# A change to a kernel

A Trainium2 kernel in Tile for eight cores. Each change is traced through the code before it is run; then its result is given, and at the end why.

## The inputs

From the reference program:

~~~python
kernel_name = 'mk_adaln_d1_jaxref_r4_b8a0bd'
~~~

The reference program's inputs, by name, type and shape, before any split over the cores:

~~~text
L0_attn_hidden_states: bfloat16 [32, 512, 256]
L0_attn_Wq: bfloat16 [256, 256]
L0_attn_bq: bfloat16 [256]
L0_attn_Wk: bfloat16 [256, 256]
L0_attn_bk: bfloat16 [256]
L0_attn_Wv: bfloat16 [256, 256]
L0_attn_bv: bfloat16 [256]
L0_attn_Wo: bfloat16 [256, 256]
L0_attn_bo: bfloat16 [256]
L0_attn_rel_bias: bfloat16 [32, 16]
L0_ffn_w_gate: bfloat16 [704, 256]
L0_ffn_w_up: bfloat16 [704, 256]
L0_ffn_w_down: bfloat16 [256, 704]
L0_c: bfloat16 [32, 256]
L0_wmod: bfloat16 [256, 1536]
~~~

## The kernel

This version passes the check below. Parts that the changes do not touch are left out, as marked.

~~~python
from contextlib import ExitStack
import ml_dtypes
import numpy as np
import concourse.bass as bass
import concourse.tile as tile
from concourse import mybir
F32 = mybir.dt.float32
F16 = mybir.dt.float16
BF16 = mybir.dt.bfloat16
I32 = mybir.dt.int32
U16 = mybir.dt.uint16
ALU = mybir.AluOpType
ACTF = mybir.ActivationFunctionType
AX = mybir.AxisListType
S = 512
D = 256
NH = 16
HD = 16
FI = 704
NB = 4
TT = 4
IB = FI // 16
NG = 16
NGU = FI // 8
NDN = D // 8
SLOT = 4 * NGU + 6 * NDN
BTW = 160
SHIFT = 3.0
WIN = 40.0
PENV = 2.0
ATT = 10.0
HALVES = ()
def input_shard_spec():
    ax = ("core_a", "core_b", "hbm")
    return {
        "L0_attn_hidden_states": (ax, None, None),
        "L0_c": (ax, None),
        "L0_ffn_w_gate": (ax, None),
        "L0_ffn_w_up": (ax, None),
        "L0_ffn_w_down": (ax, None),
    }
def _buckets(rp):
    rp = np.maximum(rp, 0)
    rf = np.maximum(rp, 1).astype(np.float32)
    large = 16 + (np.log(rf / np.float32(16)) / np.float32(np.log(4.0)) * np.float32(16)).astype(np.int32)
    return np.where(rp < 16, rp, np.minimum(large, 31))
def _constants():
    onehot = np.zeros((32, 192), np.float32)
    onehot[_buckets(np.arange(192) - 63), np.arange(192)] = 1.0
    lj = np.zeros((32, NG, NG), np.float32)
    for j in range(NG - 1):
        for i in range(NG):
            if j == 14:
                if i <= 11:
                    lj[31, j, i] = 1.0
            elif j < i:
                lj[0, j, i] = 1.0
            elif j > i + 2:
                lj[31, j, i] = 1.0
    c32 = np.concatenate([onehot, lj.reshape(32, NG * NG)], 1)
    ident = np.eye(128, dtype=np.float32)
    flip = np.concatenate([np.eye(32, dtype=np.float32)[::-1]] * 4, 0)
    c128 = np.concatenate([ident, flip], 1)
    ind = np.zeros((2, 17, 512), np.float32)
    for j in range(NG):
        ind[:, j, 32 * j : 32 * j + 32] = 1.0
    ind[0, 16] = 0.25
    ind[1, 16] = 1.0
    auq = np.zeros((NG, NH, 32), np.float32)
    sel = np.zeros((NH, NH, 32), np.float32)
    for j in range(NG):
        auq[j, :, 16 + min(j, 14)] = 1.0
    for h in range(NH):
        sel[h, h, 31] = 1.0
    auk = np.zeros((1, NH, 32), np.float32)
    auk[0, :, 31] = 1.0
    nmask = np.array([[0.0], [-1.0]], np.float32)
    bf = ml_dtypes.bfloat16
    return (
        c32.astype(bf),
        c128.astype(bf),
        ind.astype(bf),
        auq.reshape(NG, 512).astype(bf),
        sel.reshape(NH, 512).astype(bf),
        auk.reshape(1, 512).astype(bf),
        nmask,
    )
class _Buf:
    def __init__(self, kind):
        self.kind, self.slot, self.left, self.t = kind, None, 0, None
class _Plan:
    TICK, COLS = 3.4133, 3060
    def __init__(self, slots, filler):
        self.ops, self.last_w, self.readers, self.slots, self.filler = [], {}, {}, slots, filler
    def op(self, alts, t, r=(), w=(), lat=0.0, mode=None, xfer=None):
        o = {"alts": [a if len(a) == 4 else a + (0.0,) for a in alts], "t": t, "deps": set(), "lat": lat, "mode": mode, "xfer": xfer, "i": len(self.ops), "bufs": [], "done": None}
        for k in r:
            o["deps"].update(self.last_w.get(k, ()))
        for k in w:
            o["deps"].update(self.last_w.get(k, ()))
            o["deps"].update(self.readers.get(k, ()))
        for k in r:
            self.readers.setdefault(k, []).append(o["i"])
        for k in w:
            self.last_w[k] = [o["i"]]
            self.readers[k] = []
        for k in list(r) + list(w):
            b = k[0] if isinstance(k, tuple) else k
            if isinstance(b, _Buf) and b not in o["bufs"]:
                o["bufs"].append(b)
                b.left += 1
        self.ops.append(o)
        return o
    def run(self):
        ops = self.ops
        free = {k: [(0.0, i) for i in range(n)] for k, n in self.slots.items()}
        eng = {}
        users = [[] for _ in ops]
        need = [0] * len(ops)
        for o in ops:
            o["deps"].discard(o["i"])
            need[o["i"]] = len(o["deps"])
            for d in o["deps"]:
                users[d].append(o["i"])
            for e, *_ in o["alts"]:
                eng.setdefault(e, 0.0)
        ready = {o["i"] for o in ops if not need[o["i"]]}
        pe_mode = None
        seq = []
        seq_all = []
        fill = []
        now = 0.0
        dma = 0.0
        cols = {}
        self.fills = 0
        def cyc(t):
            k = int(t / self.TICK)
            if cols.get(k - 1, 0) < self.COLS:
                return 1 / 1200.0
            return 1 / 1950.0 if cols.get(k - 2, 0) >= self.COLS else 1 / 2400.0
        def pe_time(a, t):
            c = cyc(t)
            fixed, par, ns = a
            return fixed + sum(max(0.026, n * c + 0.0025) for n in ns) / par, sum(ns) * (1.0 if par == 1 else 0.0625)
        def count(t, d, n):
            while n > 0:
                k = int(t / self.TICK)
                e = (k + 1) * self.TICK
                if t + d <= e + 1e-9:
                    cols[k] = cols.get(k, 0) + n
                    return
                m = n * (e - t) / d
                cols[k] = cols.get(k, 0) + m
                n -= m
                d -= e - t
                t = e + 1e-9
        def when(o, e):
            t = 0.0
            for d in o["deps"]:
                p = ops[d]
                t = max(t, p["done"] + p["lat"] + (0.07 if p["eng"] == e else 0.16))
            return t
        while len(seq) < len(ops):
            nxt = 1e18
            moved = False
            for e in eng:
                if eng[e] > now + 1e-9:
                    nxt = min(nxt, eng[e])
                    continue
                best = None
                for i in ready:
                    o = ops[i]
                    alt = [a for a in o["alts"] if a[0] == e]
                    if not alt:
                        continue
                    if "at" not in o:
                        o["at"] = {a[0]: when(o, a[0]) for a in o["alts"]}
                    st = o["at"][e]
                    if st > now + 1e-9:
                        nxt = min(nxt, st)
                        continue
                    if len(o["alts"]) > 1 and any(
                        max(eng[a[0]], now, o["at"][a[0]]) + a[1] + a[3] < now + alt[0][1] + alt[0][3] - 1e-9 for a in o["alts"] if a[0] != e
                    ):
                        continue
                    ok = True
                    want = {}
                    for b in o["bufs"]:
                        if b.slot is None:
                            want[b.kind] = want.get(b.kind, 0) + 1
                    for k, n in want.items():
                        av = [f for f in free[k] if f[0] <= now + 1e-9]
                        if len(av) < n:
                            ok = False
                            if len(free[k]) >= n:
                                nxt = min(nxt, sorted(f[0] for f in free[k])[n - 1])
                    if not ok:
                        continue
                    if best is None or (o["t"], i) < (best[0]["t"], best[0]["i"]):
                        best = (o, alt[0])
                if best is None:
                    if e == "T" and now > 3.0:
                        k = int(now / self.TICK)
                        fk = next((q for q in self.filler[0] if any(f[0] <= now + 1e-9 for f in free[q])), None)
                        if fk and cols.get(k, 0) < self.COLS * 1.08 and len(seq) < len(ops):
                            free[fk].sort()
                            sl = free[fk].pop(0)[1]
                            d = 0.003 + 512 * cyc(now) + (0.11 if pe_mode else 0.0)
                            pe_mode = None
                            count(now, d, 512)
                            eng[e] = now + d
                            free[fk].append((now, sl))
                            fill.append((len(seq), fk, sl))
                            seq_all.append((None, lambda fk=fk, sl=sl: self.filler[1](fk, sl)))
                            self.fills += 1
                            nxt = min(nxt, eng[e])
                    continue
                o, a = best
                for b in o["bufs"]:
                    if b.slot is None:
                        free[b.kind].sort()
                        b.slot = free[b.kind].pop(0)[1]
                dur = a[1]
                if e == "T":
                    dur, n = pe_time(a[1], now)
                    if o["mode"] != pe_mode:
                        dur += 0.11
                    pe_mode = o["mode"]
                    count(now, dur, n)
                o["eng"], o["start"], o["done"] = e, now, now + dur
                eng[e] = now + dur
                if o["xfer"] is not None:
# ... lines 233 to 255 left out
def kernel(tc, ins, outs):
# ... lines 257 to 259 left out
    V, G, A, T, SY = nc.vector, nc.gpsimd, nc.scalar, nc.tensor, nc.sync
# ... lines 261 to 297 left out
    def v_(n, m=1.0):
        return 0.065 + n * 0.00104 / m
    def a_(n, ap=0):
        return 0.055 + n * 0.000833 + 0.093 * ap
    def g_(n):
        return 0.1 + n * 0.0022
    def p_(*ns):
        return (0.0, 1, ns)
    def one(e, d, f):
        return [(e, d, f)]
    with ExitStack() as es:
        cst = es.enter_context(tc.sbuf_pool(name="cst", bufs=1))
        dr = es.enter_context(tc.tile_pool(name="dr", bufs=1, space=bass.MemoryType.DRAM))
        psp = es.enter_context(tc.psum_pool(name="psp", bufs=1))
        def ctile(shape, dt, name):
            return cst.tile(shape, dt, name=name)
        real = {}
        for k, (n, shape, dt, ps) in kinds.items():
            real[k] = [(psp if ps else cst).tile(shape, dt, name=f"{k}_{i}") for i in range(n)]
        def R(b):
            return real[b.kind][b.slot]
# ... lines 319 to 322 left out
        def recip16(o, i):
            with nc.allow_low_precision(reason="the scaled hidden values are rounded to FP16 anyway"):
                V.reciprocal(o, i)
        def fill(k, i):
            T.matmul(real[k][i][:, 0:S], lhsT=zer[:, 0:128], rhs=zer[:], start=True, stop=True)
        def PG(b, dt, shape):
            ap = R(b)[0 : shape[0]]
            if dt == F16:
                ap = ap.bitcast(F16)
            n = int(np.prod(shape[1:]))
            ap = ap[:, 0:n]
            if len(shape) == 3:
                ap = ap.rearrange("p (a b) -> p a b", a=shape[1])
            elif len(shape) == 4:
                ap = ap.rearrange("p (a b c) -> p a b c", a=shape[1], b=shape[2])
            return ap
        def dma(e, t, o, i, w, r=(), kb=64):
            eng = {"SP": SY, "A": A, "G": G}[e]
            op(one(e, 0.06, lambda: eng.dma_start(out=o(), in_=i())), t, r=r, w=w, xfer=kb / 330.0)
# ... lines 342 to 361 left out
        def ld(e, t, dst, src, key, kb=64, r=()):
            dma(e, t, lambda: dst, lambda: src, [key], r=r, kb=kb)
        def xload(b, t):
            ld("SP", t, x_sb[b][:], x_in[b].rearrange("(t p) d -> p t d", p=128), f"x{b}", 256)
# ... lines 366 to 410 left out
        def f():
            pt = PG(b1, F16, [128, 2, NB])
            for c in range(2):
                T.transpose(pt[:, c, :], sil[:, 128 * c : 128 * c + 128], ident_h[0:NB, 0:NB])
# ... lines 415 to 417 left out
        def f():
            pt = PG(b2_, F32, [128, 4, NB])
            for k in range(4):
                for c in range(2):
                    T.matmul(pt[:, k, :], lhsT=wmod[:, c, 128 * k : 128 * k + 128], rhs=silT[:, c, :], start=c == 0, stop=c == 1)
        op(one("T", p_(*[4] * 8), f), 0, ["silT", "wmodT"], [b2_])
        def f():
            pt = PG(b2_, F32, [128, 4, NB])
            V.tensor_copy(modT[:, 0:2, :], pt[:, 0:2, :])
            V.tensor_scalar(modT[:, 2:4, :], pt[:, 2:4, :], 1.0, None, ALU.add)
# ... lines 428 to 444 left out
        trow_d = dr.tile([16, 192], BF16, name="trow_d")
# ... lines 446 to 453 left out
        def f():
            V.tensor_scalar(trow_b[:], PG(b3_, F32, [16, 192]), 8.0, None, ALU.mult)
# ... lines 456 to 470 left out
        def f():
            pt = PG(b4_, F32, [16, NG, NH])
            for j in range(NG):
                T.matmul(pt[:, j, :], lhsT=c32[:, 192 + NG * j : 192 + NG * j + NG], rhs=relb[:], start=True, stop=True)
# ... lines 475 to 500 left out
        def f():
            V.tensor_scalar(nsh[:, 0:64], pm[0][:, 64:], -1.0, -SHIFT, ALU.mult, ALU.add)
            V.tensor_scalar(nsh[:, 64:], pm[0][:, 127:128].to_broadcast([16, S - 64]), -1.0, -SHIFT, ALU.mult, ALU.add)
# ... lines 504 to 507 left out
            def f(g=g, b=b):
                T.matmul(PG(b, F32, [128, S]), lhsT=augq[:, 4 * g : 4 * g + 4, :], rhs=indq[:], start=True, stop=False)
                T.matmul(PG(b, F32, [128, S]), lhsT=selq[:, 4 * g : 4 * g + 4, :], rhs=nsh[:], start=False, stop=True)
# ... lines 511 to 516 left out
        mrow_d = dr.tile([NB, 4 * D], F32, name="mrow_d")
        for half in range(2):
            b = _Buf("g")
            def f(half=half, b=b):
                pt = PG(b, F32, [NB, 512])
                for c in range(2):
                    T.matmul(pt, lhsT=silT[:, c, :], rhs=wmod[:, c, 512 + 512 * half : 1024 + 512 * half], start=c == 0, stop=c == 1)
            op(one("T", p_(512, 512), f), 14, ["silT", "wmodR"], [b, (bmr, 2 * half), (bmr, 2 * half + 1)])
            op(
                one("A", a_(512), lambda half=half, b=b: A.activation(mrow()[:, 2 * half : 2 * half + 2, :], PG(b, F32, [NB, 2, D]), ACTF.Copy)),
                14,
                [b],
                [(bmr, 2 * half), (bmr, 2 * half + 1)],
            )
        op(one("V", 0.2, lambda: V.tensor_scalar(mrow()[:, 2, :], mrow()[:, 2, :], 1.0, None, ALU.add)), 14, [], [(bmr, 2)])
        for k in (0, 3):
            gt = lambda k=k: mrow()[:, k, :]
            def f(gt=gt):
                V.tensor_scalar(msg(), gt(), 0.0, 2.0, ALU.is_ge, ALU.mult)
                V.scalar_tensor_tensor(mmg(), gt(), -1.0, gt(), ALU.mult, ALU.max)
                V.tensor_scalar(mmg(), mmg(), 0.25, None, ALU.max)
                V.scalar_tensor_tensor(gt(), msg(), -1.0, mmg(), ALU.add, ALU.mult)
# ... lines 539 to 556 left out
        def f():
            for c in range(2):
                T.matmul(PG(b5_, F32, [2, D]), lhsT=bvT2[:, c, :], rhs=wq_r["Wo"][:, c, :], start=c == 0, stop=c == 1)
# ... lines 560 to 592 left out
            def f(b=b, q=q):
                for c in range(2):
                    T.transpose(PG(b, F16, [128, 2, NGU])[:, c, :], q()[:, 128 * c : 128 * c + 128], ident_h[0:NGU, 0:NGU])
# ... lines 596 to 615 left out
        def f():
            pt = PG(b6_, F16, [128, 6, NDN])
            for c in range(6):
                n = min(128, FI - 128 * c)
                T.transpose(pt[0:n, c, :], q()[:, 128 * c : 128 * c + n], ident_h[0:NDN, 0:NDN])
        op(one("T", p_(*[32] * 6), f), 28, [bq, "ident_h"], [b6_])
        def f():
            pt = PG(b6_, F16, [128, 6 * NDN])
            V.tensor_copy(wmine[:, 4 * NGU : 4 * NGU + 5 * NDN], pt[:, 0 : 5 * NDN])
            V.tensor_copy(wmine[0:64, 4 * NGU + 5 * NDN :], pt[0:64, 5 * NDN :])
        op(one("V", 0.3, f), 28, [b6_], [("wmine", 2)])
        every = [dr.tile([8, 128, TT * D], BF16, name=f"every{b}") for b in range(NB - 1)]
        ev3 = [dr.tile([8, 128, 2 * D], BF16, name="ev30"), ctile([128, 8, 2 * D], BF16, "ev31")]
# ... lines 629 to 637 left out
        def f():
            cc.remote_dma_broadcast_einops(wall[:], wmine[:], remote_sem=cc.sems[0], repeat="R p f -> S p R f")
            cc.wait_inc(cc.sems[0], 16, acquire=[wall[:]])
        op(one("G", 1.2, f), 28, [("wmine", k) for k in range(4)], ["wall"], lat=6.0)
        QT = [[ctile([128, S], F16, f"QT{i}{g}") for g in range(4)] for i in range(2)]
        KT = [[ctile([128, S], F16, f"KT{i}{g}") for g in range(4)] for i in range(2)]
        VA = [[ctile([128, 2, NH, 17], F16, f"VA{i}{t}") for t in range(2)] for i in range(2)]
# ... lines 645 to 664 left out
        def qkv(b):
# ... lines 666 to 702 left out
                def f(c=c, bp=bp):
                    for t in range(TT):
                        T.transpose(PG(bp, F16, [128, S])[:, 128 * t : 128 * t + 128], R(bh[t])[:, 128 * c : 128 * c + 128], ident_h[:])
# ... lines 706 to 728 left out
            for g in range(4):
                tg = t0 + 2 + 5 * g if b else 0.0 + 3 * g
                bp = _Buf("g")
                def f(g=g, bp=bp):
                    pt = PG(bp, F32, [128, S])
                    for c in range(2):
                        T.matmul(pt, lhsT=wkp[:, c, 4 * g : 4 * g + 4, :], rhs=hT(c), start=c == 0, stop=False)
                    T.matmul(pt, lhsT=augk[:, 4 * g : 4 * g + 4, :], rhs=indk[:], start=False, stop=True)
# ... lines 737 to 747 left out
                def f(g=g, bq=bq):
                    for c in range(2):
                        T.matmul(PG(bq, F32, [128, S]), lhsT=wqp[:, c, 4 * g : 4 * g + 4, :], rhs=hT(c), start=c == 0, stop=c == 1)
# ... lines 751 to 757 left out
                if g == 0:
                    for t2 in range(2):
                        bv = _Buf("g")
                        def f(t2=t2, bv=bv):
                            pt = PG(bv, F32, [128, 2, D])
                            for u in range(2):
                                t = 2 * t2 + u
                                for c in range(2):
                                    T.matmul(pt[:, u, :], lhsT=hT(c)[:, 128 * t : 128 * t + 128], rhs=wq_r["Wv"][:, c, :], start=c == 0, stop=c == 1)
# ... lines 767 to 787 left out
                        )
        def attn(b, ctx, half, t0, span):
            i = b % 2
            nq = S if half is None else S // 2
            qa = 0 if half is None else half * nq
            nk = S // nq
            tiles = range(TT) if half is None else range(2 * half, 2 * half + 2)
            nt = len(tiles)
            for g in range(4):
# ... lines 797 to 861 left out
                    def f(hh=hh, g=g, bP=bP, bc=bc):
                        pc = PG(bc, F32, [128, nt, 4 * 17])
                        for n in range(nt):
                            for kb in range(4):
                                T.matmul(
                                    pc[:, n, 17 * hh : 17 * hh + 17],
                                    lhsT=R(bP[kb // nk])[:, hh, nq * (kb % nk) + 128 * n : nq * (kb % nk) + 128 * n + 128],
                                    rhs=VA[i][kb // 2][:, kb % 2, 4 * g + hh, :],
                                    start=kb == 0,
                                    stop=kb == 3,
                                )
# ... lines 873 to 883 left out
                op(
                    one(
                        "V",
                        v_(64 * nt) + 0.06,
                        lambda rc=rc, pcv=pcv, g=g: V.tensor_tensor(
                            R(ctx[g // 2])[:, tiles[0] : tiles[0] + nt, 4 * (g % 2) : 4 * (g % 2) + 4, :],
                            pcv()[:, :, :, 0:16],
                            rc()[:, :, :, None].to_broadcast([128, nt, 4, HD]),
                            ALU.mult,
                        ),
                    ),
                    tg - 200,
                    ck + [br],
                    [(ctx[g // 2], g % 2, t // 2) for t in tiles[::2]],
                )
        def prep(b, t0):
            mb = modB[b]
            bwo, bof, boh, bwd = _Buf("wo"), _Buf("bof"), _Buf("boh"), _Buf("wd")
            tw = t0 - 20
            op(
                one("G", g_(512), lambda: G.tensor_tensor(R(bwo)[:], wq_r["Wo"][:], R(mb)[:, 0:1, :].to_broadcast([128, 2, D]), ALU.mult)),
                tw,
                ["Wo", mb],
                [bwo],
            )
            op(one("V", 0.33, lambda: V.tensor_tensor(R(bof)[:], bo2[:], R(mb)[0:2, 0, :], ALU.mult)), tw, ["bo2", mb], [bof])
            op(one("V", 0.2, lambda: V.tensor_copy(R(boh)[:], R(bof)[:])), tw, [bof], [boh])
            op(
                one("V", 0.33, lambda: V.scalar_tensor_tensor(R(boh)[:], R(boh)[:], nmask[:, 0:1], R(bof)[:], ALU.mult, ALU.add)),
                tw,
                [bof, "nmask"],
                [boh],
            )
            dn = wall[:, :, 4 * NGU :].rearrange("p r (c n) -> p c r n", c=6)
            for c in range(6):
                op(
                    one(
                        "G",
                        g_(256),
                        lambda c=c: G.tensor_tensor(
                            R(bwd)[:, c, :].rearrange("p (r n) -> p r n", r=8), dn[:, c], R(mb)[:, 3, :].rearrange("p (r n) -> p r n", r=8), ALU.mult
                        ),
                    ),
                    t0 - 3 + 2 * c,
                    ["wall", mb],
                    [(bwd, c)],
                )
            return bwo, boh, bwd
        def post(b, t2, ctx, w, t0, last):
            bwo, boh, bwd = w
            mb = modB[b]
            cbb, sbb = (lambda: R(mb)[:, 2, :]), (lambda: R(mb)[:, 1, :])
            if True:
                tp = t0
                bpc, ct = _Buf("g"), _Buf("cT")
                def f():
                    for c in range(2):
                        for u in range(2):
                            T.transpose(PG(bpc, F16, [128, 2, 2, 128])[:, c, u, :], R(ctx[c])[:, 2 * t2 + u], ident_h[:])
                op(one("T", p_(128, 128, 128, 128), f), tp, [(ctx[c], k, t2) for c in range(2) for k in range(2)] + ["ident_h"], [bpc, ct])
                op(one("V", v_(512, 2), lambda: V.tensor_copy(R(ct)[:], PG(bpc, F16, [128, 2, 2, 128]))), tp - 200, [bpc], [ct])
                bp, bx = _Buf("g"), _Buf("x1")
                def f(bp=bp):
                    pt = PG(bp, F32, [128, 2, D])
                    for u in range(2):
                        t = 2 * t2 + u
                        for c in range(2):
                            T.matmul(pt[:, u, :], lhsT=R(ct)[:, c, u, :], rhs=R(bwo)[:, c, :], start=c == 0, stop=False)
                        T.matmul(pt[:, u, :], lhsT=ones2[:], rhs=R(boh)[:], start=False, stop=False)
                        T.matmul(pt[:, u, :], lhsT=ident_b, rhs=x_sb[b][:, t, :], start=False, stop=True)
                op(one("T", p_(*[256] * 8), f), tp, [ct] + [bwo, boh, "ones2"] + ([("x0", 0), ("x0", 1)] if b == 0 else [f"x{b}"]), [bp, bx])
                op(
                    [("A", a_(512), lambda bp=bp, bx=bx: A.activation(R(bx)[:], PG(bp, F32, [128, 2, D]), ACTF.Copy))]
                    + [("V", v_(512), lambda bp=bp, bx=bx: V.tensor_copy(R(bx)[:], PG(bp, F32, [128, 2, D])))],
                    tp - 100,
                    [bp],
                    [bx],
                )
                bst, bmv = _Buf("sm"), _Buf("sm")
                st = lambda bst=bst: R(bst)[:, 0:12].rearrange("p (t s) -> p t s", t=2)
                mv = lambda bmv=bmv: R(bmv)[:, 0:4].rearrange("p (t s) -> p t s", t=2)
                for u in range(2):
                    op(one("V", 0.335, lambda u=u, st=st, bx=bx: V.bn_stats(st()[:, u, :], R(bx)[:, u, :])), tp, [bx], [(bst, u)])
                    op(one("V", 0.075, lambda u=u, st=st, mv=mv: V.bn_aggr(mv()[:, u, :], st()[:, u, :])), tp, [(bst, u)], [(bmv, u)])
                y, by, nm, bm = rstd_of(mv, [(bmv, 0), (bmv, 1)], 2, tp)
                bh, bg = _Buf("h2"), _Buf("mg")
                h2 = lambda bh=bh: R(bh)[:, 0 : 2 * D].rearrange("p (t d) -> p t d", t=2)
                mg = lambda bg=bg: R(bg)[:, 0 : 2 * D].rearrange("p (t d) -> p t d", t=2)
                b2 = lambda r: r()[:, None, :].to_broadcast([128, 2, D])
                for u in range(2):
                    al = []
                    for e, eng, d in (("G", G, 0.53), ("V", V, 0.27)):
                                                al.append(
                            (
                                e,
                                d,
                                lambda u=u, eng=eng, h2=h2, bx=bx, y=y, nm=nm: eng.tensor_scalar(
                                    h2()[:, u, :], R(bx)[:, u, :], y()[:, u : u + 1], nm()[:, u : u + 1], ALU.mult, ALU.add
                                ),
                                PENV if e == "V" and not last else 0.0,
                            )
                        )
                    if last:
                        al.append(
                            (
                                "A",
                                a_(256, 2) + 0.04,
                                lambda u=u, h2=h2, bx=bx, y=y, nm=nm: A.activation(
                                    h2()[:, u, :], R(bx)[:, u, :], ACTF.Identity, scale=y()[:, u : u + 1], bias=nm()[:, u : u + 1]
                                ),
                            )
                        )
                    op(al, tp + 1, [bx, by, bm], [(bh, u)])
                def flex(fn, n, r, w, t, last=last, nv=None):
                    al = [("G", g_(n), lambda: fn(G))]
                    al.append(("V", nv or v_(n), lambda: fn(V), 0.0 if last else PENV))
                    op(al, t, r, w)
                hk = [(bh, 0), (bh, 1)]
                flex(lambda e, h2=h2: e.tensor_tensor(h2(), h2(), b2(cbb), ALU.mult), 512, [mb], hk, tp + 1)
                flex(lambda e, h2=h2: e.tensor_tensor(h2(), h2(), b2(sbb), ALU.add), 512, [mb], hk, tp + 1)
                ba, bs, bi, bq = _Buf("sm"), _Buf("sm"), _Buf("sm"), _Buf("xq")
                am, sc, iv = ((lambda q=q: R(q)[:, 0:32]) for q in (ba, bs, bi))
                f3 = lambda t: t.rearrange("p t (a b) -> p (t a) b", b=16)
                bc = lambda t: t[:, :, None].to_broadcast([128, 32, 16])
                tq = tp + 3
                op(one("V", v_(512), lambda am=am, h2=h2: V.tensor_reduce(am(), f3(h2()), AX.X, ALU.max, apply_absolute_value=True)), tq, hk, [ba])
                op(one("V", 0.1, lambda am=am, sc=sc: V.tensor_scalar(sc(), am(), 1.0 / 6.0, 1e-12, ALU.mult, ALU.max)), tq, [ba], [bs])
                op(one("V", 0.27, lambda iv=iv, sc=sc: V.reciprocal(iv(), sc())), tq, [bs], [bi])
                flex(lambda e, h2=h2, iv=iv: e.tensor_tensor(f3(h2()), f3(h2()), bc(iv()), ALU.mult), 512, [bi], hk, tq)
                op(
                    one("V", v_(512, 2), lambda mg=mg, h2=h2: V.tensor_single_scalar(mg().bitcast(I32), h2().bitcast(I32), 0x7F800000, ALU.bitwise_and)),
                    tq,
                    hk,
                    [bg],
                )
                op(one("V", v_(512, 2), lambda mg=mg: V.tensor_scalar(mg(), mg(), 1.0, 1.5 * 2.0**22, ALU.max, ALU.mult)), tq, [], [bg])
                flex(lambda e, h2=h2, mg=mg: e.tensor_tensor(h2(), h2(), mg(), ALU.add), 512, [bg], hk, tq)
                flex(lambda e, h2=h2, mg=mg: e.tensor_tensor(h2(), h2(), mg(), ALU.subtract), 512, [bg], hk, tq)
                flex(lambda e, h2=h2, sc=sc, bq=bq: e.tensor_tensor(f3(R(bq)[:]), f3(h2()), bc(sc()), ALU.mult), 512, hk + [bs], [bq], tq)
                te = tp + 10
                bp, bxT = _Buf("g"), _Buf("xT")
                def f(bp=bp, bq=bq):
                    for u in range(2):
                        for c in range(2):
                            T.transpose(PG(bp, F16, [128, 2, 2, 128])[:, u, c, :], R(bq)[:, u, 128 * c : 128 * c + 128], ident_h[:])
                op(one("T", p_(128, 128, 128, 128), f), te, [bq, "ident_h"], [bp, bxT])
                op(one("V", v_(512, 2), lambda bp=bp, bxT=bxT: V.tensor_copy(R(bxT)[:], PG(bp, F16, [128, 2, 2, 128]))), te - 20, [bp], [bxT])
                n_hq = 2 * b + t2
                if n_hq < 3:
                    bhq = hqb[n_hq]
                else:
                    bhq = _Buf("hq")
                h4 = lambda bhq=bhq: R(bhq)[:, :, 0:FI].rearrange("p t (j b) -> p t j b", j=16)
                for u in range(2):
                    for qt in range(2):
                        bgu, btg, bta = _Buf("s"), _Buf("tg"), _Buf("ta")
                        tu = te + 1 + 2 * u + qt
                        def f(u=u, qt=qt, bgu=bgu, bxT=bxT):
                            for k in range(2):
                                for c in range(2):
                                    T.matmul(
                                        R(bgu)[:, S * k : S * k + 4 * NGU].rearrange("p (r n) -> p r n", r=4),
                                        lhsT=R(bxT)[:, u, c, :],
                                        rhs=wall[:, 4 * qt : 4 * qt + 4, (2 * k + c) * NGU : (2 * k + c + 1) * NGU],
                                        start=c == 0,
                                        stop=c == 1,
                                    )
                        op(one("T", p_(352, 352, 352, 352), f), tu, [bxT, "wall"], [bgu, btg, bta, (bhq, u, qt)])
                        gv = lambda k, bgu=bgu: R(bgu)[:, S * k : S * k + 4 * NGU]
                        op(
                            one("A", a_(352), lambda btg=btg, gv=gv: A.activation(R(btg)[:], gv(0), ACTF.Tanh, scale=64.0)),
                            tu - 200,
                            [bgu],
                            [btg],
                        )
                        op(
                            one(
                                "V",
                                v_(352),
                                lambda btg=btg, gv=gv, bta=bta: V.scalar_tensor_tensor(R(bta)[:], R(btg)[:], 1.0, gv(0), ALU.add, ALU.mult),
                            ),
                            tu - 200,
                            [btg, bgu],
                            [bta],
                        )
                        op(
                            one(
                                "V",
                                v_(352),
                                lambda u=u, qt=qt, bta=bta, gv=gv, h4=h4: V.tensor_tensor(
                                    h4()[:, u].rearrange("p j b -> p b j")[:, 22 * qt : 22 * qt + 22, :],
                                    R(bta)[:].rearrange("p (b j) -> p b j", j=16),
                                    gv(1).rearrange("p (b j) -> p b j", j=16),
                                    ALU.mult,
                                ),
                            ),
                            tu - 200,
                            [bta, bgu],
                            [(bhq, u, qt)],
                        )
                hk4 = [(bhq, u, half) for u in range(2) for qt in range(2)]
                th_ = te + 6
                bab, bs1, bs2, bs3 = _Buf("ab"), _Buf("sm"), _Buf("sm"), _Buf("sm")
                ab = lambda bab=bab: R(bab)[:]
                hs = lambda q=bs1: R(q)[:].bitcast(F32)[:, 0:64]
                s3 = lambda q, dt: None
                def f(bhq=bhq, bab=bab):
                    V.tensor_single_scalar(
                        R(bab)[:].rearrange("p t j b -> p t (j b)").bitcast(U16), R(bhq)[:, :, 0:FI].bitcast(U16), 0x7FFF, ALU.bitwise_and
                    )
                op(one("V", v_(1408, 4), f), th_, hk4, [bab])
                for n in (8, 4, 2, 1):
                    op(
                        one("V", v_(88 * n, 2), lambda n=n, ab=ab: V.tensor_tensor(ab()[:, :, 0:n, :], ab()[:, :, 0:n, :], ab()[:, :, n : 2 * n, :], ALU.max)),
                        th_,
                        [],
                        [bab],
                    )
                hsv = lambda u, bs1=bs1, bs2=bs2: R((bs1, bs2)[u])[:, 0:IB]
                h16 = lambda k, bs3=bs3: R(bs3)[:].bitcast(F16)[:, 0:128] if k == 0 else None
                bs4 = _Buf("sm")
                hs16 = lambda bs3=bs3: R(bs3)[:].bitcast(F16)[:, 0 : 2 * IB].rearrange("p (t b) -> p t b", t=2)
                hi16 = lambda bs4=bs4: R(bs4)[:].bitcast(F16)[:, 0 : 2 * IB].rearrange("p (t b) -> p t b", t=2)
                for u in range(2):
                    bsu = (bs1, bs2)[u]
                    op(
                        one("V", 0.11, lambda u=u, hsv=hsv, ab=ab: V.tensor_scalar(hsv(u), ab()[:, u, 0, :], 2.0**14 / 6.0, 2.0**-14, ALU.mult, ALU.max)),
                        th_,
                        [bab],
                        [bsu],
                    )
                    op(one("V", 0.1, lambda u=u, hsv=hsv, hs16=hs16: V.tensor_copy(hs16()[:, u, :], hsv(u))), th_, [bsu], [(bs3, u)])
                    op(one("V", 0.35, lambda u=u, hsv=hsv, hi16=hi16: recip16(hi16()[:, u, :], hsv(u))), th_, [bsu], [(bs4, u)])
                bo = lambda t: t[:, :, None, :].to_broadcast([128, 2, 16, IB])
                hu = lambda bhq=bhq: R(bhq)[:, :, 0:FI].bitcast(U16)
                op(one("V", v_(1408, 2), lambda h4=h4, hi16=hi16: V.tensor_tensor(h4(), h4(), bo(hi16()), ALU.mult)), th_, [(bs4, 0), (bs4, 1)], hk4)
                op(one("V", v_(1408, 4), lambda hu=hu: V.tensor_scalar(hu(), hu(), 256.0, None, ALU.add)), th_, [], hk4)
                op(one("V", v_(1408, 4), lambda hu=hu: V.tensor_single_scalar(hu(), hu(), 0xFE00, ALU.bitwise_and)), th_, [], hk4)
                for u in range(2):
                    al = [
                        (e, d, lambda u=u, eng=eng, h4=h4, hs16=hs16: eng.tensor_tensor(h4()[:, u], h4()[:, u], hs16()[:, u, None, :].to_broadcast([128, 16, IB]), ALU.mult), PENV if e == "V" and not last else 0.0)
                        for e, eng, d in (("V", V, v_(704, 2)), ("G", G, g_(704)))
                    ]
                    op(al, th_, [(bs3, u)], [(bhq, u, qt) for qt in range(2)])
                for u in range(2):
                    t = 2 * t2 + u
                    bp, bT, bo_ = _Buf("g"), _Buf("hqT"), _Buf("g")
                    def f(u=u, bp=bp, bhq=bhq):
                        for c in range(6):
                            T.transpose(PG(bp, F16, [128, 6, 128])[:, c, :], R(bhq)[:, u, 128 * c : 128 * c + 128], ident_h[:])
                    op(one("T", p_(*[128] * 6), f), th_ + 1, [(bhq, u, qt) for qt in range(2)] + [bhq, "ident_h"], [bp, bT])
                    op(
                        [("V", v_(768, 2), lambda bp=bp, bT=bT: V.tensor_copy(R(bT)[:], PG(bp, F16, [128, 6, 128])))]
                        + [("A", a_(768), lambda bp=bp, bT=bT: A.activation(R(bT)[:], PG(bp, F16, [128, 6, 128]), ACTF.Copy))],
                        th_ - 200,
                        [bp],
                        [bT],
                    )
                    def f(bT=bT, bo_=bo_):
                        for c in range(6):
                            n = min(128, FI - 128 * c)
                            T.matmul(PG(bo_, F32, [128, D]), lhsT=R(bT)[0:n, c, :], rhs=R(bwd)[0:n, c, :], start=c == 0, stop=c == 5)
                    op(one("T", p_(*[256] * 6), f), th_ + 1, [bT] + [(bwd, c) for c in range(6)], [bo_])
                    op(
                        one(
                            "V",
                            v_(256),
                            lambda u=u, t=t, bo_=bo_, bx=bx: V.scalar_tensor_tensor(
                                (om3[t2][:, u * D : (u + 1) * D] if b == NB - 1 else omine[b][:, t * D : (t + 1) * D]), PG(bo_, F32, [128, D]), 64.0, R(bx)[:, u, :], ALU.mult, ALU.add
                            ),
                        ),
                        th_ - 200,
                        [bo_, bx],
                        [("om", b, t)],
                    )
        def send(b, t2, t0):
            if b < NB - 1:
                def f():
                    cc.remote_dma_broadcast_einops(every[b][:], omine[b][:], remote_sem=cc.sems[1 + b], repeat="R p f -> S R p f")
                    cc.wait_inc(cc.sems[1 + b], 16, acquire=[every[b][:]])
                op(one("G", 1.2, f), t0, [("om", b, t) for t in range(TT)], [("ev", b)], lat=6.0)
                ov = out[:, :, :].rearrange("(r b) (t p) d -> b r p t d", b=NB, p=128)
                for r in range(8):
                    dma("SP", t0, lambda r=r: ov[b, r], lambda r=r: every[b][r].rearrange("p (t d) -> p t d", t=TT), [("out", b, r)], [("ev", b)], 512)
                return
            def f():
                cc.remote_dma_broadcast_einops(
                    ev3[t2][:], om3[t2][:], remote_sem=cc.sems[1 + b + t2], repeat="R p f -> S p R f" if t2 else "R p f -> S R p f"
                )
                cc.wait_inc(cc.sems[1 + b + t2], 16, acquire=[ev3[t2][:]])
            op(one("G", 1.2, f), t0, [("om", b, 2 * t2), ("om", b, 2 * t2 + 1)], [("ev", b, t2)], lat=4.0)
            ov = out[:, :, :].rearrange("(r b) (t p) d -> b r p t d", b=NB, p=128)
            for r in range(8):
                dma(
                    "SP",
                    t0,
                    lambda r=r: ov[b, r][:, 2 * t2 : 2 * t2 + 2],
                    lambda r=r: (ev3[t2][:, r] if t2 else ev3[t2][r]).rearrange("p (t d) -> p t d", t=2),
                    [("out", b, t2, r)],
                    [("ev", b, t2)],
                    128,
                )
        qkv(0)
        for b in range(NB):
            if b + 1 < NB:
                qkv(b + 1)
            ctx = [_Buf("ctx") for c in range(2)]
            w = prep(b, WIN * (b + 1))
            if b in HALVES:
                for half in range(2):
                    attn(b, ctx, half, WIN * b + ATT + 0.5 * WIN * half, 0.5 * WIN)
                    post(b, half, ctx, w, WIN * b + 0.5 * WIN * (half + 1) + 2, b == NB - 1)
            else:
                attn(b, ctx, None, WIN * b + ATT, WIN)
                for t2 in range(2):
                    post(b, t2, ctx, w, WIN * (b + 1) + 6 * t2, b == NB - 1)
            for t2 in range(2):
                if b == NB - 1 or t2 == 1:
                    send(b, t2, WIN * (b + 1) + 20)
        seq = plan.run()
        print("planned end", plan.end)
        with tc.manual_schedule():
            for o, fn in seq:
                fn()
~~~

## The check

Each version is built for the chip and then run in the instruction-level simulator with its race detector on. The run must end, and the outputs must be finite and agree with the reference within bounds. A version can fail by a data race, a semaphore race, a deadlock, NaN or inf, wrong values, a read of memory that it has not written, or a refusal by the build. The simulator fills memory that was never written with NaN and refuses most reads of bytes that still belong to an earlier tile. Tile gives a tile its slot at its first write; tiles of one tag take their slots in the order in which the code first writes them, while other ready work may be reordered; a deadlock over slots is found when the kernel is built.

## Change 1, to the kernel above

~~~diff
--- before.py
+++ after.py
@@ -29,7 +29,7 @@
 WIN = 40.0
 PENV = 2.0
 ATT = 10.0
-HALVES = ()
+HALVES = (0,)
 def input_shard_spec():
     ax = ("core_a", "core_b", "hbm")
     return {
~~~

### Trace

1. The diff has one hunk: `HALVES = ()` becomes `HALVES = (0,)`. For b = 0 the main loop takes `for half in range(2)` and calls `attn(0, ctx, half, ...)` then `post(0, half, ...)`. Touched: the attention shapes, the `ctx` keys, the plan times of batch 0, and the name `half` in the kernel's scope. No pool, tag or semaphore is added.

2. Shapes in attn. For half 0, `nq` = 256, `qa` = 0, `nk` = 2, `tiles` = 0..1, `nt` = 2. For half 1, `qa` = 256 and `tiles` = 2..3. The printed matmul takes `bP[kb // nk]` at columns 256 * (kb % 2) + 128 * n. The last trip, kb = 3 and n = 1, gives 384:512 of `bP[1]`, within a 512-wide head row. `PG(bc, F32, [128, 2, 68])` is 136 fp32, or 544 bytes, under one bank. The score and exp lines are left out.

3. Are the ctx keys complete? Half 0 writes `(ctx[g // 2], g % 2, 0)` for g = 0..3, and half 1 writes the same with 1. `post` reads `(ctx[c], k, t2)` for both c and k. Each transpose reads `R(ctx[c])[:, 2 * t2 + u]`, so t2 = 0 needs tiles 0 and 1 only. This dependency is exact.

4. Does the send see all of batch 0? `if b == NB - 1 or t2 == 1: send(...)` runs after both posts. It reads `("om", 0, t)` for t = 0..3, all of which are written by the two posts. This place holds.

5. Which `half` does `post` use? Its signature is `post(b, t2, ctx, w, t0, last)`, without `half`, yet it has `hk4 = [(bhq, u, half) for u in range(2) for qt in range(2)]`. The name comes from `kernel`. Formerly the last binding shown was the `mrow_d` loop, which ended at 1. The keys were then (u, 1) twice, and the abs pass followed the later quarter, qt = 1. The new main loop rebinds the name: `post(0, 0)` sees 0, `post(0, 1)` sees 1, and later batches keep 1.

6. Consequence for `post(0, 0)`. The products are written under `(bhq, u, qt)`: (0,0), (0,1), (1,0), (1,1), covering columns b = 22 * qt to 22 * qt + 21. The abs pass reads all of `R(bhq)[:, :, 0:FI]` but declares only (0,0) and (1,0). Nothing in the plan makes it follow (1,1), which has the latest `tu`, te + 4.

7. Could priority still save the order? The product has t = tu - 200 and the abs pass t = te + 6, so the product wins whenever both are ready. Readiness decides. After (1,0) the abs pass is ready 0.07 later on V. The (1,1) chain needs four 352-column matmuls (about 0.59 at the 2.4 GHz rate), a Tanh of `a_(352)` = 0.35, cross-engine gaps of 0.16, and then two V passes of 0.43 each. V could take the abs pass between the `scalar_tensor_tensor` of (1,1) and its product only if that product were unready. It could also take it earlier, if Tanh lags. With Scalar also carrying the second half's attention, a lag is plausible. The slot count of `s` is left out, so the exact plan cannot be formed.

8. Does Tile restore the intended order? The plan's sequence is emitted under `manual_schedule` as `for o, fn in seq: fn()`. An abs pass emitted before the (1,1) product is simply an earlier read. Semaphores would preserve that wrong order, so the result is not a data race.

9. What would the early pass read? It reads u = 1, b = 22..43 of `hqb[0]`, for n_hq = 0: the first batch and half in post's order. The first three uses take the prepared `hqb` buffers, and the transposes read up to column 767 with the plain key `bhq`. That suggests an initial write aimed at the pad, but its extent is left out. If columns 0:704 were not written, the NaN fill passes through the 0x7FFF mask into the max tree. If they were written, the block scales come from stale data and the values are finite but wrong.

10. The later writers share the flaw: the reciprocal multiply, `+ 256.0` and the 0xFE00 mask also name `hk4`. The final scale names both qt. A product arriving after the multiply would be scaled up without having been scaled down.

11. Weighing: shapes, ctx keys and sends hold. The fault is the captured `half` = 0 in the first post, which drops the dependency on the last quarter. It depends on the planned timing, which favours the early read. NaN in the block scales is the expected first symptom, ahead of finite wrong values, and a pass remains possible if the plan orders the product first.

Verdict before the run: it produces NaN or inf (chance of passing: 24 in 100).

### Result

The version read memory that it had not written, or went out of bounds.

~~~text
concourse.bass_interp.WorkerFailure: Worker process crashed during simulation: 1 (exit code 1), 2 (exit code 1), 3 (exit code 1), 4 (exit code 1), 5 (exit code 1), 6 (exit code 1), 7 (exit code 1), 8 (exit code 1)
Worker 1 raised RuntimeError: Attempt to read data for sbuf tensor hq_0_158 (id: 57) accessed memory that's partially uninitialized
(The other workers' errors are in this exception's `raised`, and on stderr.)
~~~

## Trying a fix

Steps 5 and 6 found this fault: with `half` = 0 in `post(0, 0)`, `hk4` omits `(bhq, 1, 1)`. The refused `hq_0_158` is likely the first prepared `hq` buffer, `hqb[0]`, read by the absolute-value pass before its last product. Building `hk4` from `qt` names all four written quarters.

~~~diff
--- before.py
+++ after.py
@@ -1082,5 +1082,5 @@
                             [(bhq, u, qt)],
                         )
-                hk4 = [(bhq, u, half) for u in range(2) for qt in range(2)]
+                hk4 = [(bhq, u, qt) for u in range(2) for qt in range(2)]
                 th_ = te + 6
                 bab, bs1, bs2, bs3 = _Buf("ab"), _Buf("sm"), _Buf("sm"), _Buf("sm")
~~~

The absolute-value pass and the in-place passes now depend on all four products, so no planned order can read `hq` early. Every batch gains the two qt = 0 keys, which add edges only from earlier writers and bring no cycle or space. The plan shifts, and a left-out line or the split attention of batch 0 may hide a second fault, such as another incomplete key or a slot shortage. Chance of passing: 77 in 100.

The patched version passed the check.

The run confirms that naming `qt` cures the fault with `HALVES = (0,)` kept; the patched version was not run on a chip. No part of the change or needed overlap is given up, and no other printed key uses `half` this way. "Every batch gains the two qt = 0 keys" is false for `post(0, 0)`: it had those and gains the qt = 1 keys. Tying the buffer to `hqb[0]` guesses at left-out lines.

## Why change 1 failed

The rule is in the code: `op` derives order only from the declared keys, so a pass that reads all of `R(bhq)[:, :, 0:FI]` must be ordered after every write of those columns, by their keys or through another op that already follows them. Before the change, `half` was left at 1, so the pass followed the last quarter. The declared keys were incomplete even then. A chip would be harmed too: the emitted order itself is wrong, so the block scales would come from stale columns.

The trace in hindsight. The trace found the right cause but not the first symptom. Steps 5 and 6 decide the case and hold.

Step 11 is false in "NaN in the block scales is the expected first symptom". The check refuses the unwritten read itself, before any scale exists. Step 9's "the NaN fill passes through the 0x7FFF mask" fails here for the same reason.

Step 7 leaves as a condition "only if that product were unready". `when` adds 0.07 on the same engine, so the product is always unready when V ends the `scalar_tensor_tensor`, and a ready mask pass can be taken there.

Step 9's doubt is settled: part of the buffer was unwritten at the read. Steps 7 and 9 rested on left-out slot counts and `hqb` preparation. Step 10's later passes use the same `hk4`, so the patched version covers them as well.

To carry over. When a change binds a loop variable in an enclosing function, check every nested function that reads that name, above all where it forms dependency keys. Compare the keys declared with the columns actually read.
